# A change to a kernel

A Trainium2 kernel in raw Bass. Each change is traced through the code before it is run; then its result is given, and at the end why.

## The inputs

From the reference program:

~~~python
kernel_name = 'mk_conv_attn_hybrid_d2_conv_nhwc128_65abf6'
~~~

The reference program's inputs, by name, type and shape:

~~~text
x: float32 [16, 56, 56, 128]
L0_conv_w_qkv: float32 [128, 384]
L0_conv_pos_emb: float32 [13, 13]
L0_conv_w_out: float32 [128, 128]
L0_conv_b_out: float32 [128]
L1_attn_W: float32 [384, 128]
L1_attn_b: float32 [384]
L1_ffn_W: float32 [128, 128]
L1_ffn_V: float32 [128, 128]
L1_ffn_gamma: float32 [128]
L1_ffn_beta: float32 [128]
~~~

## The kernel

This version passes the check below. Parts that the changes do not touch are left out, as marked.

~~~python
from contextlib import ExitStack
import concourse.bass as bass
from concourse import mybir
F32 = mybir.dt.float32
ALU = mybir.AluOpType
ACT = mybir.ActivationFunctionType
AX = mybir.AxisListType
B, H, W, C = 16, 56, 56, 128
T = H * W
WS, DISP = 7, 3
HEADS, HD = 4, 32
WIN = WS * WS
NWR = H // WS
NWC = W // WS
ROWTOK = WS * W
NU = B * NWR
WPAD = 64
GROUP = 4
GN_EPS, LN_EPS, BN_EPS, DEN_EPS = 1e-5, 1e-5, 1e-5, 1e-6
CH = 112
NCH = T // CH
NC2 = B * NCH // 2
GI = 4
NG = B // GI
COLS = B * NCH
SB = 4
NSB = CH // SB
WARM = 16
AGREE = 5e-7
def at_least(eng, sem, value):
    if not isinstance(value, int) or value > 0:
        eng.wait_ge(sem, value)
def pipeline(eng, step, first, last, lo, hi):
    for n in range(first, lo):
        step(n, n % 2)
    if lo < hi:
        with eng.Fori(lo // 2, hi // 2) as m:
            step(m * 2, 0)
            step(m * 2 + 1, 1)
    for n in range(hi, last):
        step(n, n % 2)
def apart(eng, passed):
    eng.sem_inc(passed, 1)
def inside(n, count):
    return not isinstance(n, int) or 0 <= n < count
def build(nc, x, w_qkv, pos_emb, w_out, b_out, attn_wt, attn_b, ffn_w, ffn_wt, ffn_vt, gamma, beta,
          ident_d, head_mask_d, v_mask_d, shift_mask_d, causal_d, group_d, keep_d, out, agree=AGREE):
    x1 = nc.dram_tensor("x1", (B, T, C), F32, kind="Internal").ap()
    t2 = nc.dram_tensor("t2", (B, T, C), F32, kind="Internal").ap()
    top = ExitStack()
    def sb(name, shape, stack=top):
        return stack.enter_context(nc.sbuf_tensor("k_" + name, shape, F32))
    bank = [top.enter_context(nc.psum_tensor(f"k_bank{i}", [128, 512], F32)) for i in range(8)]
    ident = sb("ident", [128, 128])
    ones = sb("ones", [128, 128])
    exponent = sb("exponent", [128, B])
    gn_rstd = sb("gn_rstd", [128, B])
    gn_shift = sb("gn_shift", [128, B])
    ln2_rstd = sb("ln2_rstd", [CH, COLS])
    ln2_shift = sb("ln2_shift", [CH, COLS])
    gram = sb("gram", [128, C + 1])
    gn_statistics(nc, x, ident_d, group_d, ident, ones, exponent, gn_rstd, gn_shift, bank)
    window_attention(nc, x, x1, w_qkv, pos_emb, w_out, b_out, head_mask_d, v_mask_d, shift_mask_d,
                     ident, gn_rstd, gn_shift, bank)
    linear_attention(nc, x1, t2, attn_wt, attn_b, causal_d, keep_d, ident, exponent, ln2_rstd, ln2_shift, gram, bank)
    recurrence(nc, t2, out, ffn_w, ffn_wt, ffn_vt, gamma, beta, ident, ones, exponent, ln2_rstd, ln2_shift, gram,
               bank, agree)
    top.close()
def gn_statistics(nc, x, ident_d, group_d, ident, ones, exponent, gn_rstd, gn_shift, bank):
    P, TT = CH, T // CH
    ctx = ExitStack()
    with ctx:
        def sb(name, shape):
            return ctx.enter_context(nc.sbuf_tensor("gn_" + name, shape, F32))
        def sem(name):
            return ctx.enter_context(nc.semaphore(name))
        xi = sb("xi", [P, 2, TT * C])
        sq = sb("sq", [P, 2, TT * C])
        part = sb("part", [P, 2, 2, C])
        group = sb("group", [128, 128])
        sums = sb("sums", [128, 2 * B])
        moments = sb("moments", [128, 2, B])
        work = sb("work", [128, 3, B])
        consts = sem("gn_consts")
        loaded = [sem(f"gn_loaded{i}") for i in range(2)]
        ones_set, exponent_set = sem("gn_ones"), sem("gn_exponent")
        squared = sem("gn_squared")
        reduced = sem("gn_reduced")
        summed = sem("gn_summed")
        sums_out = sem("gn_sums_out")
        grouped = sem("gn_grouped")
        chain, rooted = sem("gn_chain"), sem("gn_rooted")
        with nc.Block() as block:
            @block.sync
            def _(sp):
                sp.dma_start(ident[:, :], ident_d).then_inc(consts, 16)
                sp.dma_start(group[:, :], group_d).then_inc(consts, 16)
                def step(n, k):
                    at_least(sp, squared, n - 1)
                    at_least(sp, reduced, n - 1)
                    sp.dma_start(xi[:, k, :], x[bass.ds(n, 1)].rearrange("a t c -> (a t c)")
                                 .rearrange("(p f) -> p f", p=P)).then_inc(loaded[k], 16)
                pipeline(sp, step, 0, B, 2, B)
            @block.scalar
            def _(act):
                def step(n, k):
                    act.wait_ge(loaded[k], (n // 2 + 1) * 16)
                    at_least(act, reduced, n - 1)
                    nc.scalar.activation(sq[:, k, :], xi[:, k, :], ACT.Square).then_inc(squared, 1)
                pipeline(act, step, 0, B, 2, B)
            @block.vector
            def _(dve):
                nc.vector.memset(ones[:, :], 1.0).then_inc(ones_set, 1)
                def step(n, k):
                    dve.wait_ge(loaded[k], (n // 2 + 1) * 16)
                    at_least(dve, summed, n - 1)
                    nc.vector.tensor_reduce(part[:, k, 0, :], xi[:, k, :].rearrange("p (t c) -> p c t", c=C),
                                            AX.X, ALU.add)
                    dve.wait_ge(squared, n + 1)
                    nc.vector.tensor_reduce(part[:, k, 1, :], sq[:, k, :].rearrange("p (t c) -> p c t", c=C),
                                            AX.X, ALU.add).then_inc(reduced, 1)
                pipeline(dve, step, 0, B, 2, B)
                dve.wait_ge(summed, B)
                nc.vector.tensor_copy(sums[:, :], bank[0][:, 0:2 * B]).then_inc(sums_out, 1)
                dve.wait_ge(grouped, 1)
                done = [0]
                def link(ins):
                    done[0] += 1
                    ins.then_inc(chain, 1)
                    dve.wait_ge(chain, done[0])
                link(nc.vector.tensor_scalar(moments[:, :, :].rearrange("p a b -> p (a b)"), bank[1][:, 0:2 * B],
                                             1.0 / (T * GROUP), None, ALU.mult))
                mean, square = moments[:, 0, :], moments[:, 1, :]
                link(nc.vector.tensor_tensor(work[:, 0, :], mean, mean, ALU.mult))
                link(nc.vector.tensor_tensor(work[:, 1, :], square, work[:, 0, :], ALU.subtract))
                link(nc.vector.tensor_scalar(work[:, 2, :], work[:, 1, :], 0.0, GN_EPS, ALU.max, ALU.add))
                dve.wait_ge(rooted, 1)
                link(nc.vector.scalar_tensor_tensor(gn_shift[:, :], mean, -1.0, gn_rstd[:, :], ALU.mult, ALU.mult))
            @block.gpsimd
            def _(pool):
                nc.gpsimd.memset(exponent[:, :], -0.5).then_inc(exponent_set, 1)
                pool.wait_ge(exponent_set, 1)
                pool.wait_ge(chain, 4)
                nc.gpsimd.tensor_tensor(gn_rstd[:, :], work[:, 2, :], exponent[:, :], ALU.pow).then_inc(rooted, 1)
            @block.tensor
            def _(pe):
                pe.wait_ge(ones_set, 1)
                def step(n, k):
                    pe.wait_ge(reduced, n + 1)
                    for j in range(2):
                        mm = nc.tensor.matmul(bank[0][:, bass.ds(n + j * B, 1)], part[:, k, j, :],
                                              ones[0:P, 0:1], start=True, stop=True)
                    mm.then_inc(summed, 1)
                pipeline(pe, step, 0, B, 2, B)
                pe.wait_ge(consts, 32)
                pe.wait_ge(sums_out, 1)
                nc.tensor.matmul(bank[1][:, 0:2 * B], group[:, :], sums[:, :], start=True, stop=True).then_inc(grouped, 1)
def window_attention(nc, x, x1, w_qkv, pos_emb, w_out, b_out, head_mask_d, v_mask_d, shift_mask_d,
                     ident, gn_rstd, gn_shift, bank):
    ctx = ExitStack()
    with ctx:
        def sb(name, shape):
            return ctx.enter_context(nc.sbuf_tensor("wa_" + name, shape, F32))
        def sem(name):
            return ctx.enter_context(nc.semaphore(name))
        HW_ = NWC // 2
        HC = HW_ * WIN
# ... lines 168 to 206 left out
        def rows(dram, n, first, count):
            image, wr = n // NWR, n % NWR
            r = (wr * WS + (DISP + first)) % H
            return dram[bass.ds(image, 1), bass.ds(r * W, count * W), :].rearrange("a t c -> (a t) c")
        def kept(n):
            return xb[:, bass.ds(n % 4, 1)].rearrange("p s a b -> p (s a) b")
        run = dict(first=-3, last=NU + 2, lo=4, hi=NU - 4)
        with nc.Block() as block:
            @block.sync
            def _(sp):
                sp.dma_start(wqkv[:, :], w_qkv).then_inc(consts, 16)
                sp.dma_start(wout[:, :], w_out).then_inc(consts, 16)
                sp.dma_start(bout[:, :], bass.AP(b_out.tensor, 0, [[0, CH], [1, C]])).then_inc(consts, 16)
                sp.dma_start(head_mask[:, :], head_mask_d).then_inc(consts, 16)
                sp.dma_start(v_mask[:, :], v_mask_d).then_inc(consts, 16)
                sp.dma_start(shift_mask[:, :, :, :, :].rearrange("p a b c d -> p (a b c d)"), shift_mask_d).then_inc(consts, 16)
                sp.wait_ge(prep, 1)
                for half in (0, WPAD):
                    for q in range(WIN):
                        r, c = q // WS, q % WS
                        src = pos_emb[WS - 1 - r:2 * WS - 1 - r, WS - 1 - c:2 * WS - 1 - c]
                        sp.dma_start(position[half + q:half + q + 1, :].rearrange("p (a b) -> p a b", a=WS),
                                     src.unsqueeze(0)).then_inc(consts, 16)
                sp.wait_ge(prep, 2)
                def step(n, k):
                    if inside(n + 3, NU):
                        at_least(sp, x_turned, n + 2)
                        at_least(sp, x_kept, n + 2)
                        kl = 1 - k
                        for tile, count in ((slice(0, 2), 4), (2, 2), (3, 1)):
                            first = {4: 0, 2: 4, 1: 6}[count]
                            src = rows(x, n + 3, first, count)
                            if count == 4:
                                sp.dma_start(xw[:, kl, 0:2, :], src.rearrange("(a p) c -> p a c", p=CH)).then_inc(loaded[kl], 16)
                            else:
                                sp.dma_start(xw[0:count * W, kl, tile, :], src).then_inc(loaded[kl], 16)
                    if inside(n - 1, NU):
                        sp.wait_ge(summed, n)
                        ks = 1 - k
                        sp.dma_start(rows(x1, n - 1, 0, 4).rearrange("(a p) c -> p a c", p=CH), y[:, ks, 0:2, :]).then_inc(stored[ks], 16)
                        sp.dma_start(rows(x1, n - 1, 4, 2), y[:, ks, 2, :]).then_inc(stored[ks], 16)
                        sp.dma_start(rows(x1, n - 1, 6, 1), y[0:W, ks, 3, :]).then_inc(stored[ks], 16)
                pipeline(sp, step, **run)
                for k in range(2):
                    sp.wait_ge(stored[k], NU // 2 * 48)
            @block.tensor
            def _(pe):
                pe.wait_ge(consts, 16 * (6 + 2 * WIN))
                pe.wait_ge(prep, 2)
                def scores(n, k, h):
# ... lines 257 to 261 left out
                    for w in range(HW_):
                        c = (h * HW_ + w) * WIN
                        part = slice(WPAD * (w % 2), WPAD * (w % 2) + WPAD)
                        mm = nc.tensor.matmul(b_s[part, (w // 2) * HEADS * WIN:(w // 2 + 1) * HEADS * WIN],
                                              qT[k][:, c:c + WPAD], kb[:, k, :, c:c + WIN], start=True, stop=True)
                    mm.then_inc(scored, 1)
                def turn_probabilities(n, k, h):
# ... lines 269 to 272 left out
                    for p in range(2):
                        for hp in range(2):
                            q = p * 2 + hp
                            mm = nc.tensor.transpose(b_pt[0:2 * WIN, q * 128:(q + 1) * 128],
                                                     prob[:, k, h, p, 2 * hp:2 * hp + 2, :].rearrange("p a b -> p (a b)"), ident[:, :])
                    mm.then_inc(p_turned, 1)
                def attend(n, k, h):
# ... lines 280 to 284 left out
                    for hp in range(2):
                        for w in range(HW_):
                            c = (h * HW_ + w) * WIN
                            i = WPAD * (w % 2)
                            mm = nc.tensor.matmul(b_ot[64 * hp:64 * hp + 64, c:c + WIN],
                                                  vb[:, k, h, w, 64 * hp:64 * hp + 64],
                                                  pT[:, h, w // 2, hp, i:i + WIN], start=True, stop=True)
                    mm.then_inc(attended, 1)
                def queries(n, k):
                    if inside(n, NU):
                        pe.wait_ge(x_normed, n + 1)
                        at_least(pe, q_out, n)
                        nc.tensor.matmul(b_q[:, 0:ROWTOK], wqkv[:, 0:C], xd[:, k, :, 0, :], start=True, stop=True).then_inc(q_ready, 1)
                def keys(n, k):
                    if inside(n, NU):
                        at_least(pe, k_out, n)
                        nc.tensor.matmul(b_k[:, 0:ROWTOK], wqkv[:, C:2 * C], xd[:, k, :, 0, :], start=True, stop=True).then_inc(k_ready, 1)
                def values(n, k, h):
                    if not inside(n, NU):
# ... lines 304 to 306 left out
                    for w in range(HW_):
                        tokens = xd[:, k, h * HW_ + w].rearrange("p a b -> p (a b)")
                        mm = nc.tensor.matmul(b_v[0:2 * WIN, w * C:(w + 1) * C], tokens,
                                              wqkv[:, 2 * C:3 * C], start=True, stop=True)
                    mm.then_inc(v_ready, 1)
                def turn_tokens(n, k):
# ... lines 313 to 316 left out
                    for t in range(4):
                        p = CH if t < 3 else W
                        mm = nc.tensor.transpose(b_tx[:, t * CH:t * CH + p], xw[0:p, k, t, :], ident[0:p, 0:p])
                    mm.then_inc(x_turned, 1)
                def project(n, k):
# ... lines 322 to 325 left out
                    for t in range(4):
                        p = CH if t < 3 else W
                        ot = oT[:, k, 2 * t:2 * t + p // W, :].rearrange("p a b -> p (a b)")
                        mm = nc.tensor.matmul(b_y[0:p, t * C:(t + 1) * C], ot, wout[:, :], start=True, stop=True)
                    mm.then_inc(projected, 1)
                def step(n, k):
# ... lines 332 to 389 left out
                def queries_out(n, k):
                    if not inside(n, NU):
                        return
                    dve.wait_ge(q_ready, n + 1)
                    at_least(dve, scored, (n - 1) * 2)
                    nc.vector.tensor_scalar(qT[k][:, 0:ROWTOK], b_q[:, 0:ROWTOK],
                                            float(HD) ** -0.5, None, ALU.mult).then_inc(q_out, 1)
                def values_out(n, k, h):
                    if not inside(n, NU):
                        return
                    dve.wait_ge(v_ready, n * 2 + h + 1)
                    at_least(dve, attended, (n - 2) * 2 + h + 1)
                    nc.vector.tensor_tensor(vb[:, k, h], b_v[0:2 * WIN, :].rearrange("p (w c) -> p w c", w=HW_),
                                            v_mask[:, :].unsqueeze(1).broadcast_to([2 * WIN, HW_, C]), ALU.mult).then_inc(v_out, 1)
# ... lines 404 to 414 left out
            def _(act):
                def normalise(n, k):
                    if not inside(n, NU):
                        return
                    act.wait_ge(x_turned, n + 1)
                    at_least(act, v_ready, (n - 2) * 2 + 2)
                    at_least(act, k_ready, n - 1)
                    src = b_tx[:, 0:ROWTOK].rearrange("p (r c) -> p r c", r=WS)
                    image = bass.ds(n // NWR, 1)
                    windows = xd[:, k, :, 0, :].rearrange("p w (r c) -> p w r c", r=WS)
                    edge = WS - DISP
                    for dst, s in ((windows[:, 0:NWC - 1], src[:, :, DISP:W - edge].rearrange("p r (w c) -> p w r c", c=WS)),
                                   (windows[:, NWC - 1, :, 0:edge], src[:, :, W - edge:W]),
                                   (windows[:, NWC - 1, :, edge:WS], src[:, :, 0:DISP])):
                        last = nc.scalar.activation(dst, s, ACT.Identity,
                                                    bias=gn_shift[:, image], scale=gn_rstd[:, image])
                    last.then_inc(x_normed, 1)
                def keys_out(n, k):
                    if not inside(n, NU):
                        return
                    act.wait_ge(k_ready, n + 1)
                    at_least(act, k_spread, n)
                    nc.scalar.activation(kT[:, :], b_k[:, 0:ROWTOK], ACT.Copy).then_inc(k_out, 1)
                def exps(n, k, h):
                    if inside(n, NU):
                        act.wait_ge(lowered, n * 2 + h + 1)
                        flat = prob[:, k, h].rearrange("p a b c -> p (a b c)")
                        nc.scalar.activation(flat, flat, ACT.Exp).then_inc(raised, 1)
                def probabilities_out(n, k, h):
                    if not inside(n, NU):
                        return
                    act.wait_ge(p_turned, n * 2 + h + 1)
                    at_least(act, attended, n * 2 + h - 1)
                    nc.scalar.activation(pT[:, h].rearrange("p a b c -> p (a b c)"), b_pt[0:2 * WIN, :], ACT.Copy).then_inc(p_out, 1)
                def attended_out(n, k):
                    if not inside(n, NU):
                        return
                    act.wait_ge(attended, n * 2 + 2)
                    at_least(act, projected, n - 1)
                    src = b_ot[:, 0:ROWTOK].rearrange("p (w r c) -> p w r c", w=NWC, r=WS)
                    dst = oT[:, k]
                    nc.scalar.activation(dst[:, :, DISP:W - (WS - DISP)].rearrange("p r (w c) -> p w r c", c=WS),
                                         src[:, 0:NWC - 1], ACT.Copy)
                    nc.scalar.activation(dst[:, :, W - (WS - DISP):W], src[:, NWC - 1, :, 0:WS - DISP], ACT.Copy)
                    nc.scalar.activation(dst[:, :, 0:DISP], src[:, NWC - 1, :, WS - DISP:WS], ACT.Copy).then_inc(o_out, 1)
                def step(n, k):
                    exps(n - 1, 1 - k, 1)
                    probabilities_out(n - 1, 1 - k, 0)
                    exps(n, k, 0)
                    probabilities_out(n - 1, 1 - k, 1)
                    keys_out(n + 1, 1 - k)
                    attended_out(n - 1, 1 - k)
                    normalise(n + 2, k)
                pipeline(act, step, **run)
            @block.gpsimd
            def _(pool):
                pool.wait_ge(consts, 16 * (6 + 2 * WIN))
                pool.wait_ge(prep, 2)
                def lower(n, k, h):
                    if not inside(n, NU):
                        return
                    pool.wait_ge(peaked, n * 2 + h + 1)
                    s = prob[:, k, h].rearrange("p a b c -> p (a b) c")
                    nc.gpsimd.tensor_tensor(s, s, peak[:, h, :].unsqueeze(2).broadcast_to([128, 2 * HEADS, WIN]),
                                            ALU.subtract).then_inc(lowered, 1)
                def weigh(n, k, h):
                    if not inside(n, NU):
                        return
                    pool.wait_ge(inverted, n * 2 + h + 1)
                    s = prob[:, k, h].rearrange("p a b c -> p (a b) c")
                    nc.gpsimd.tensor_tensor(s, s, inv[:, h, :].unsqueeze(2).broadcast_to([128, 2 * HEADS, WIN]),
                                            ALU.mult).then_inc(weighted, 1)
                def spread_keys(n, k):
                    if not inside(n, NU):
                        return
                    pool.wait_ge(k_out, n + 1)
                    at_least(pool, scored, (n - 1) * 2)
                    nc.gpsimd.tensor_tensor(kb[:, k], kT[:, :].unsqueeze(1).broadcast_to([128, HEADS, ROWTOK]),
                                            head_mask[:, :].unsqueeze(2).broadcast_to([128, HEADS, ROWTOK]),
                                            ALU.mult).then_inc(k_spread, 1)
                def keep_tokens(n, k):
                    if not inside(n, NU):
                        return
                    pool.wait_ge(loaded[k], (n // 2 + 1) * 48)
                    at_least(pool, summed, n - 3)
                    apart(pool, passed)
                    nc.gpsimd.tensor_tensor(kept(n), xw[:, k], bout[:, :].unsqueeze(1).broadcast_to([CH, 4, C]),
                                            ALU.add).then_inc(x_kept, 1)
                def double_tokens(n, k):
                    if inside(n, NU):
                        pool.wait_ge(x_normed, n + 1)
                        apart(pool, passed)
                        nc.gpsimd.tensor_copy(xd[:, k, :, 1, :], xd[:, k, :, 0, :]).then_inc(x_doubled, 1)
                def step(n, k):
                    double_tokens(n + 1, 1 - k)
                    weigh(n - 1, 1 - k, 1)
                    lower(n, k, 0)
                    spread_keys(n + 1, 1 - k)
                    weigh(n, k, 0)
                    lower(n, k, 1)
                    keep_tokens(n + 2, k)
                pipeline(pool, step, **run)
def linear_attention(nc, x1, t2, attn_wt, attn_b, causal_d, keep_d, ident, exponent, ln2_rstd, ln2_shift, gram, bank):
    ctx = ExitStack()
    with ctx:
        def sb(name, shape):
            return ctx.enter_context(nc.sbuf_tensor("la_" + name, shape, F32))
        def sem(name):
            return ctx.enter_context(nc.semaphore(name))
        E = C + 1
        UNITS = NCH // 2
# ... lines 526 to 532 left out
        mv = sb("mv", [CH, 2, 2, 2])
        rstd = sb("rstd", [CH, 2, 2])
        shift = sb("shift", [CH, 2, 2])
        u = sb("u", [CH, 2, 2, C])
        uT = sb("uT", [128, 2, 2 * CH])
# ... lines 538 to 573 left out
        def chunks(dram, n):
            image, part = n // UNITS, n % UNITS
            return dram[bass.ds(image, 1), bass.ds(part * (2 * CH), 2 * CH), :].rearrange("o (a p) c -> p (o a) c", p=CH)
        def slot4(tile, n):
            return tile[:, bass.ds(n % 4, 1)].rearrange("p s a b -> p (s a) b")
        def column(tile, n, a):
            return tile[:, bass.ds(n * 2 + a, 1)]
        run = dict(first=-3, last=NC2 + 2, lo=4, hi=NC2 - 4)
        with nc.Block() as block:
            @block.sync
            def _(sp):
                sp.dma_start(wt[:, :], attn_wt).then_inc(consts, 16)
                sp.dma_start(bqk[:, :], attn_b[0:2 * C].rearrange("(a p) -> p a", p=C), allow_slow_non_contiguous=True).then_inc(consts, 16)
                sp.dma_start(bv[:, :], bass.AP(attn_b.tensor, 2 * C, [[0, CH], [1, C]])).then_inc(consts, 16)
                sp.dma_start(causal[:, :], causal_d).then_inc(consts, 16)
                sp.dma_start(keep[:, :], keep_d).then_inc(consts, 16)
                def step(n, k):
                    if inside(n + 3, NC2):
                        at_least(sp, attended, n * 2)
                        kl = 1 - k
                        at_least(sp, loaded[kl], (n + 3) // 2 * 16)
                        sp.dma_start(slot4(xc, n + 3), chunks(x1, n + 3)).then_inc(loaded[kl], 16)
                    if inside(n - 1, NC2):
                        sp.wait_ge(attended, n * 2)
                        ks = 1 - k
                        at_least(sp, stored[ks], (n - 1) // 2 * 16)
                        sp.dma_start(chunks(t2, n - 1), slot4(tn, n - 1)).then_inc(stored[ks], 16)
                pipeline(sp, step, **run)
                for k in range(2):
                    sp.wait_ge(stored[k], NC2 // 2 * 16)
            @block.tensor
            def _(pe):
                pe.wait_ge(consts, 80)
                pe.wait_ge(prep, 1)
                nc.tensor.matmul(b_gram[:, 0:E], zero[:, 0:C], zero[:, C:C + E], start=True, stop=False, skip_group_check=True)
                def turn_tokens(n, k):
                    if not inside(n, NC2):
                        return
                    pe.wait_ge(normed, n * 2 + 2)
                    at_least(pe, u_out, n)
                    for a in range(2):
                        mm = nc.tensor.transpose(b_u[:, a * CH:(a + 1) * CH], u[:, k, a, :], ident[0:CH, 0:CH])
                    mm.then_inc(u_turned, 1)
                def project(n, k):
# ... lines 618 to 621 left out
                    for j in range(2):
                        mm = nc.tensor.matmul(b_qk[:, j * 2 * CH:(j + 1) * 2 * CH], wt[:, j * C:(j + 1) * C], uT[:, k, :],
                                              start=True, stop=True)
                    mm.then_inc(qk_ready, 1)
                    at_least(pe, v_out, n)
                    for a in range(2):
                        mm = nc.tensor.matmul(b_v[0:CH, a * C:(a + 1) * C], uT[:, k, a * CH:(a + 1) * CH],
                                              wt[:, 2 * C:3 * C], start=True, stop=True)
                    mm.then_inc(v_ready, 1)
                def inner(n, k):
# ... lines 632 to 635 left out
                    for a in range(2):
                        mm = nc.tensor.transpose(b_kt[0:CH, a * C:(a + 1) * C], fqk[:, k, 1, a * CH:(a + 1) * CH], ident[:, :])
                    mm.then_inc(k_turned, 1)
                    at_least(pe, a_out, n)
                    for a in range(2):
                        c = slice(a * CH, (a + 1) * CH)
                        mm = nc.tensor.matmul(b_at[0:CH, c], fqk[:, k, 1, c], fqk[:, k, 0, c], start=True, stop=True)
                    mm.then_inc(a_ready, 1)
                def outer(n, k):
# ... lines 645 to 649 left out
                    for a in range(2):
                        mm = nc.tensor.matmul(b_kv[:, a * E:(a + 1) * E], kt[:, k, a, :], ve[:, k, a, :], start=True, stop=True)
                    mm.then_inc(kv_ready, 1)
                    pe.wait_ge(a_out, n + 1)
                    at_least(pe, attended, n * 2)
                    for a in range(2):
                        nc.tensor.matmul(b_num[0:CH, a * E:(a + 1) * E], aT[:, k, a, :], ve[:, k, a, :], start=True, stop=False)
                        pe.wait_ge(kept if a == 0 else moved, n + 1)
                        mm = nc.tensor.matmul(b_num[0:CH, a * E:(a + 1) * E], fqk[:, k, 0, a * CH:(a + 1) * CH], state[:, a, :],
                                              start=False, stop=True)
                    mm.then_inc(num_ready, 1)
                def moments(n, k):
                    if not inside(n, NC2):
                        return
                    pe.wait_ge(normed2, n * 2 + 2)
                    for a in range(2):
                        mm = nc.tensor.matmul(b_gram[:, 0:E], u2[:, k, a, 0:C], u2[:, k, a, :], start=False,
                                              stop=isinstance(n, int) and n == NC2 - 1 and a == 1, skip_group_check=True)
                    mm.then_inc(counted, 1)
                def step(n, k):
                    inner(n, k)
                    turn_tokens(n + 1, 1 - k)
                    outer(n, k)
                    moments(n - 1, 1 - k)
                    project(n + 1, 1 - k)
                pipeline(pe, step, **run)
            @block.scalar
            def _(act):
                act.wait_ge(consts, 80)
                def normalise(n, k):
                    if not inside(n, NC2):
                        return
                    act.wait_ge(shifted, n + 1)
                    act.wait_ge(loaded[k], (n // 2 + 1) * 16)
                    at_least(act, u_turned, n - 1)
                    src = slot4(xc, n)
                    for a in range(2):
                        nc.scalar.activation(u[:, k, a, :], src[:, a], ACT.Identity, bias=shift[:, k, a:a + 1],
                                             scale=rstd[:, k, a:a + 1]).then_inc(normed, 1)
                def turned_out(n, k):
                    if not inside(n, NC2):
                        return
                    act.wait_ge(u_turned, n + 1)
                    at_least(act, v_ready, n - 1)
                    nc.scalar.activation(uT[:, k, :], b_u[:, 0:2 * CH], ACT.Copy).then_inc(u_out, 1)
                def features(n, k):
                    if not inside(n, NC2):
                        return
                    act.wait_ge(qk_ready, n + 1)
                    at_least(act, qk_out, n * 2)
                    for j in range(2):
                        src = b_qk[:, j * 2 * CH:(j + 1) * 2 * CH]
                        nc.scalar.activation(raised[:, j, :], src, ACT.Exp, bias=bqk[:, j:j + 1]).then_inc(qk_raised, 1)
                        nc.scalar.activation(positive[:, j, :], src, ACT.Relu, bias=bqk[:, j:j + 1]).then_inc(qk_raised, 1)
                def keys_out(n, k):
                    if not inside(n, NC2):
                        return
                    act.wait_ge(k_turned, n + 1)
                    at_least(act, kv_ready, n - 1)
                    nc.scalar.activation(kt[:, k].rearrange("p a b -> p (a b)"), b_kt[0:CH, 0:2 * C], ACT.Copy).then_inc(k_out, 1)
                def normalise2(n, k):
                    if not inside(n, NC2):
                        return
                    act.wait_ge(shifted2, n + 1)
                    at_least(act, counted, n - 1)
                    src = slot4(tn, n)
                    for a in range(2):
                        nc.scalar.activation(u2[:, k, a, 0:C], src[:, a], ACT.Identity, bias=column(ln2_shift, n, a),
                                             scale=column(ln2_rstd, n, a)).then_inc(normed2, 1)
                def step(n, k):
                    keys_out(n, k)
                    turned_out(n + 1, 1 - k)
                    normalise2(n - 1, 1 - k)
                    normalise(n + 2, k)
                    features(n + 1, 1 - k)
                pipeline(act, step, **run)
            @block.gpsimd
            def _(pool):
                pool.wait_ge(prep, 1)
                def features(n, k):
                    if not inside(n, NC2):
                        return
                    at_least(pool, num_ready, n - 1)
                    pool.wait_ge(qk_raised, n * 4 + 4)
                    at_least(pool, qk_out, n * 2)
                    apart(pool, passed)
                    nc.gpsimd.tensor_scalar(capped[:, :, :], raised[:, :, :], 1.0, None, ALU.min).then_inc(qk_capped, 1)
                    pool.wait_ge(qk_capped, n + 1)
                    nc.gpsimd.tensor_tensor(fqk[:, k], capped[:, :, :], positive[:, :, :], ALU.add).then_inc(qk_out, 2)
                def statistics(n, k, which, moments, known, sem_eps, sem_root, sem_minus, sem_done, rstd_out, shift_out):
                    if not inside(n, NC2):
                        return
                    pool.wait_ge(known, n * 2 + 2)
                    at_least(pool, sem_done, n)
                    apart(pool, passed)
                    nc.gpsimd.tensor_scalar(spread[:, which, :], moments[:, k, :, 1], LN_EPS, None, ALU.add).then_inc(sem_eps, 1)
                    nc.gpsimd.tensor_scalar(minus[:, which, :], moments[:, k, :, 0], -1.0, None, ALU.mult).then_inc(sem_minus, 1)
                    pool.wait_ge(sem_eps, n + 1)
                    apart(pool, passed)
                    nc.gpsimd.tensor_tensor(rstd_out, spread[:, which, :], exponent[0:CH, 0:2], ALU.pow).then_inc(sem_root, 1)
                    pool.wait_ge(sem_minus, n + 1)
                    pool.wait_ge(sem_root, n + 1)
                    apart(pool, passed)
                    nc.gpsimd.tensor_tensor(shift_out, minus[:, which, :], rstd_out, ALU.mult).then_inc(sem_done, 1)
                def step(n, k):
                    if inside(n + 2, NC2):
                        at_least(pool, normed, n * 2 + 2)
                    statistics(n + 2, k, 0, mv, aggregated, spread_out, rooted, minus_out, shifted, rstd[:, k, :], shift[:, k, :])
                    features(n + 1, 1 - k)
                    if inside(n, NC2):
                        both = bass.ds(n * 2, 2)
                        statistics(n, k, 1, mv2, aggregated2, spread_out2, rooted2, minus_out2, shifted2,
                                   ln2_rstd[:, both], ln2_shift[:, both])
                pipeline(pool, step, **run)
# ... lines 764 to 834 left out
                def step(n, k):
                    inner_out(n, k)
                    advance(n, k)
                    measure(n + 2, k)
                    values_out(n + 1, 1 - k)
                    attend(n, k)
# ... lines 841 to 843 left out
def recurrence(nc, t2, out, ffn_w, ffn_wt, ffn_vt, gamma, beta, ident, ones, exponent, ln2_rstd, ln2_shift, gram, bank, agree):
    ctx = ExitStack()
    with ctx:
        def sb(name, shape, dtype=F32):
            return ctx.enter_context(nc.sbuf_tensor("sc_" + name, shape, dtype))
        def sem(name):
            return ctx.enter_context(nc.semaphore(name))
        E = C + 1
        I32 = mybir.dt.int32
        w = sb("w", [128, C])
        wT = sb("wT", [128, C])
        vT = sb("vT", [128, C])
        gb = sb("gb", [128, 2])
        scaled = sb("scaled", [128, C])
        fT = sb("fT", [128, C])
        prod = sb("prod", [128, C])
        cols = sb("cols", [128, 8])
        bn_rstd = sb("bn_rstd", [128, 1])
        rstd = sb("scan_rstd", [CH, NG, CH])
        shift = sb("scan_shift", [CH, NG, CH])
        start = sb("start", [128, COLS])
        final = sb("final", [128, COLS])
        gap = sb("gap", [128, B, NCH - 1])
        worst = sb("worst", [128, 1])
        worst_row = sb("worst_row", [1, 128])
        flag_f = sb("flag_f", [1, 1])
        flag = sb("flag", [1, 1], I32)
        consts, chain, pchain = sem("sc_consts"), sem("sc_chain"), sem("sc_pchain")
        rooted = sem("sc_rooted")
        with nc.Block() as block:
            @block.sync
            def _(sp):
                sp.dma_start(w[:, :], ffn_w).then_inc(consts, 16)
                sp.dma_start(wT[:, :], ffn_wt).then_inc(consts, 16)
                sp.dma_start(vT[:, :], ffn_vt).then_inc(consts, 16)
                sp.dma_start(gb[:, 0:1], gamma.rearrange("(p a) -> p a", a=1)).then_inc(consts, 16)
                sp.dma_start(gb[:, 1:2], beta.rearrange("(p a) -> p a", a=1)).then_inc(consts, 16)
            @block.tensor
            def _(pe):
                pe.wait_ge(consts, 80)
                nc.tensor.matmul(bank[0][:, 0:C], gram[:, 0:C], wT[:, :], start=True, stop=True).then_inc(pchain, 1)
                nc.tensor.matmul(bank[1][:, 0:1], wT[:, :], gram[:, C:E], start=True, stop=True).then_inc(pchain, 1)
                pe.wait_ge(chain, 1)
                nc.tensor.matmul(bank[2][:, 0:1], prod[:, :], ones[:, 0:1], start=True, stop=True).then_inc(pchain, 1)
                for i, table in enumerate((ln2_rstd, ln2_shift)):
                    for g in range(NG):
                        last = nc.tensor.transpose(bank[4 + i][0:CH, g * CH:(g + 1) * CH], table[:, g * CH:(g + 1) * CH],
                                                   ident[0:CH, 0:CH])
                last.then_inc(pchain, 1)
                pe.wait_ge(chain, 8)
                nc.tensor.transpose(bank[3][:, 0:C], scaled[:, :], ident[:, :]).then_inc(pchain, 1)
            @block.vector
            def _(dve):
                done = [0]
                def link(ins):
                    done[0] += 1
                    ins.then_inc(chain, 1)
                    dve.wait_ge(chain, done[0])
                mean, square, square_mean, var, root, scale = (cols[:, i:i + 1] for i in range(6))
                shift_bn = cols[:, 6:7]
                dve.wait_ge(consts, 80)
                dve.wait_ge(pchain, 1)
                link(nc.vector.tensor_tensor(prod[:, :], bank[0][:, 0:C], wT[:, :], ALU.mult))
                dve.wait_ge(pchain, 3)
                link(nc.vector.tensor_scalar(mean, bank[1][:, 0:1], 1.0 / (B * T), None, ALU.mult))
                link(nc.vector.tensor_scalar(square, bank[2][:, 0:1], 1.0 / (B * T), None, ALU.mult))
                link(nc.vector.tensor_tensor(square_mean, mean, mean, ALU.mult))
                link(nc.vector.tensor_tensor(var, square, square_mean, ALU.subtract))
                link(nc.vector.tensor_scalar(root, var, 0.0, BN_EPS, ALU.max, ALU.add))
                dve.wait_ge(rooted, 1)
                link(nc.vector.tensor_tensor(scale, bn_rstd[:, :], gb[:, 0:1], ALU.mult))
                link(nc.vector.tensor_scalar(scaled[:, :], w[:, :], scale, None, ALU.mult))
                link(nc.vector.tensor_tensor(cols[:, 7:8], mean, scale, ALU.mult))
                link(nc.vector.tensor_tensor(shift_bn, gb[:, 1:2], cols[:, 7:8], ALU.subtract))
                dve.wait_ge(pchain, 4)
                nc.vector.tensor_copy(rstd[:, :, :].rearrange("p a b -> p (a b)"), bank[4][0:CH, 0:NG * CH])
                nc.vector.tensor_copy(shift[:, :, :].rearrange("p a b -> p (a b)"), bank[5][0:CH, 0:NG * CH])
                dve.wait_ge(pchain, 5)
                nc.vector.tensor_copy(fT[:, :], bank[3][:, 0:C])
                nc.vector.memset(start[:, :], 0.5)
            @block.gpsimd
            def _(pool):
                pool.wait_ge(chain, 6)
                nc.gpsimd.tensor_tensor(bn_rstd[:, :], cols[:, 4:5], exponent[:, 0:1], ALU.pow).then_inc(rooted, 1)
        shift_bn = cols[:, 6:7]
        scan(nc, t2, None, CH - WARM, fT, vT, shift_bn, rstd, shift, start, final, ident, bank, "warm")
        hand_over(nc, start, final)
        scan(nc, t2, out, 0, fT, vT, shift_bn, rstd, shift, start, final, ident, bank, "main")
        compared, worst_turned = sem("sc_compared"), sem("sc_worst_turned")
        with nc.Block() as block:
            @block.vector
            def _(dve):
                done = [0]
                def link(ins):
                    done[0] += 1
                    ins.then_inc(compared, 1)
                    dve.wait_ge(compared, done[0])
                ends = final[:, :].rearrange("p (b c) -> p b c", b=B)[:, :, 0:NCH - 1]
                begins = start[:, :].rearrange("p (b c) -> p b c", b=B)[:, :, 1:NCH]
                link(nc.vector.tensor_tensor(gap[:, :, :], ends, begins, ALU.subtract))
                link(nc.vector.tensor_tensor(gap[:, :, :], gap[:, :, :], gap[:, :, :], ALU.mult))
                link(nc.vector.tensor_scalar(gap[:, :, :], gap[:, :, :], agree * abs(agree), None, ALU.is_le))
                link(nc.vector.tensor_reduce(worst[:, :], gap[:, :, :].rearrange("p a b -> p (a b)"), AX.X, ALU.min))
                dve.wait_ge(worst_turned, 1)
                link(nc.vector.tensor_reduce(worst_row[:, 0:1], bank[0][0:1, 0:128], AX.X, ALU.min))
                link(nc.vector.tensor_scalar(flag_f[:, :], worst_row[:, 0:1], -1.0, 1.0, ALU.mult, ALU.add))
                link(nc.vector.tensor_copy(flag[:, :], flag_f[:, :]))
            @block.tensor
            def _(pe):
                pe.wait_ge(compared, 4)
                nc.tensor.transpose(bank[0][0:1, 0:128], worst[:, :], ident[:, :]).then_inc(worst_turned, 1)
        again = nc.values_load(flag[0:1, 0:1], min_val=0, max_val=1)
        with nc.If(again > 0):
            with nc.Fori(0, NCH - 1):
                hand_over(nc, start, final)
                scan(nc, t2, out, 0, fT, vT, shift_bn, rstd, shift, start, final, ident, bank, "again")
def hand_over(nc, start, final):
    with nc.Block() as block:
        @block.vector
        def _(dve):
            begins = start[:, :].rearrange("p (b c) -> p b c", b=B)
            ends = final[:, :].rearrange("p (b c) -> p b c", b=B)
            nc.vector.tensor_copy(begins[:, :, 1:NCH], ends[:, :, 0:NCH - 1])
            nc.vector.memset(begins[:, :, 0:1], 0.0)
def scan(nc, t2, out, s0, fT, vT, shift_bn, rstd, shift, start, final, ident, bank, name):
    ctx = ExitStack()
    with ctx:
        def sb(label, shape):
            return ctx.enter_context(nc.sbuf_tensor(f"{name}_{label}", shape, F32))
        def sem(label):
            return ctx.enter_context(nc.semaphore(f"{name}_{label}"))
        NB = (CH - s0) // SB
        NT = NB * SB
        tb = sb("tb", [CH, 4, NG, SB, C])
        ub = sb("ub", [CH, 2, NG, SB, C])
        ob = sb("ob", [CH, 2, NG, SB, C])
        uT = sb("uT", [128, 2, COLS])
        y = sb("y", [128, 2, COLS])
        b_state, b_u, b_y = bank[0:2], bank[2:4], bank[4:6]
        loaded = [sem(f"loaded{i}") for i in range(2)]
        stored = [sem(f"stored{i}") for i in range(2)]
        u_scaled, u_made, u_turned, u_out = sem("u_scaled"), sem("u_made"), sem("u_turned"), sem("u_out")
        w_done, v_done, y_made, y_turned, summed = sem("w_done"), sem("v_done"), sem("y_made"), sem("y_turned"), sem("summed")
        final_out, passed = sem("final_out"), sem("passed")
        def steps(dram, j):
            return dram.rearrange("b t d -> (b t d)").rearrange("(g p s d) -> p g s d", g=NG, p=CH, s=CH)[:, :, bass.ds(j * SB + s0, SB), :]
        def slot4(tile, j):
            return tile[:, bass.ds(j % 4, 1)].rearrange("p o g s c -> p (o g) s c")
        short = NB < 8
        run = dict(first=-3, last=NB + 2, lo=2 if not short else NB + 2, hi=NB - 4 if not short else NB + 2)
        with nc.Block() as block:
            @block.sync
            def _(sp):
                def step(j, k):
                    if inside(j + 3, NB):
                        kl = 1 - k
                        if out is not None:
                            at_least(sp, summed, j * SB)
                        at_least(sp, u_made, j)
                        at_least(sp, loaded[kl], (j + 3) // 2 * 16)
                        sp.dma_start(slot4(tb, j + 3), steps(t2, j + 3)).then_inc(loaded[kl], 16)
                    if out is not None and inside(j - 1, NB):
                        sp.wait_ge(summed, j * SB)
                        sp.dma_start(steps(out, j - 1), ob[:, 1 - k]).then_inc(stored[1 - k], 16)
                pipeline(sp, step, **run)
                if out is not None:
                    for k in range(2):
                        sp.wait_ge(stored[k], NB // 2 * 16)
            @block.gpsimd
            def _(pool):
                def step(j, k):
                    j, k = j + 1, 1 - k
                    if not inside(j, NB):
                        return
                    pool.wait_ge(loaded[k], (j // 2 + 1) * 16)
                    at_least(pool, u_turned, (j - 1) * SB)
                    apart(pool, passed)
                    src = slot4(tb, j)
                    now = bass.ds(j * SB + s0, SB)
                    nc.gpsimd.tensor_tensor(ub[:, k], src, rstd[:, :, now].unsqueeze(3).broadcast_to([CH, NG, SB, C]),
                                            ALU.mult).then_inc(u_scaled, 1)
                    pool.wait_ge(u_scaled, j + 1)
                    apart(pool, passed)
                    nc.gpsimd.tensor_tensor(ub[:, k], ub[:, k], shift[:, :, now].unsqueeze(3).broadcast_to([CH, NG, SB, C]),
                                            ALU.add).then_inc(u_made, 1)
                pipeline(pool, step, **run)
            @block.tensor
            def _(pe):
                def turn_tokens(t, j, k, i):
                    if not inside(t, NT):
                        return
                    pe.wait_ge(u_made, j + 1)
                    at_least(pe, u_out, t - 1)
                    for g in range(NG):
                        mm = nc.tensor.transpose(b_u[i % 2][:, g * CH:(g + 1) * CH], ub[:, k, g, i, :], ident[0:CH, 0:CH])
                    mm.then_inc(u_turned, 1)
                def input_part(t, i):
                    if not inside(t, NT):
                        return
                    pe.wait_ge(u_out, t + 1)
                    at_least(pe, y_made, t - 1)
                    nc.tensor.matmul(b_state[i % 2][:, 0:COLS], fT[:, :], uT[:, i % 2, :], start=True, stop=False).then_inc(w_done, 1)
                def state_part(t, i):
                    if not inside(t, NT):
                        return
                    at_least(pe, y_made, t)
                    before = start[:, :] if isinstance(t, int) and t == 0 else y[:, 1 - i % 2, :]
                    nc.tensor.matmul(b_state[i % 2][:, 0:COLS], vT[:, :], before, start=False, stop=True).then_inc(v_done, 1)
                def turn_states(t, i):
                    if out is None or not inside(t, NT):
                        return
                    pe.wait_ge(y_made, t + 1)
                    at_least(pe, summed, t - 1)
                    for g in range(NG):
                        mm = nc.tensor.transpose(b_y[i % 2][0:CH, g * C:(g + 1) * C], y[:, i % 2, g * CH:(g + 1) * CH], ident[:, :])
                    mm.then_inc(y_turned, 1)
                def step(j, k):
                    for i in range(SB):
                        t = j * SB + i
                        ahead = (j, k, i + 2) if i + 2 < SB else (j + 1, 1 - k, i + 2 - SB)
                        turn_tokens(t + 2, *ahead)
                        state_part(t, i)
                        turn_states(t - 1, i + 1)
                        input_part(t + 1, i + 1)
                pipeline(pe, step, **run)
            @block.vector
            def _(dve):
                def turned_out(t, i):
                    if not inside(t, NT):
                        return
                    dve.wait_ge(u_turned, t + 1)
                    at_least(dve, w_done, t - 1)
                    nc.vector.tensor_copy(uT[:, i % 2, :], b_u[i % 2][:, 0:COLS]).then_inc(u_out, 1)
                def residual(t, j, k, i):
                    if out is None or not inside(t, NT):
                        return
                    dve.wait_ge(y_turned, t + 1)
                    dve.wait_ge(loaded[k], (j // 2 + 1) * 16)
                    at_least(dve, stored[k], j // 2 * 16)
                    nc.vector.tensor_tensor(ob[:, k, :, i, :], b_y[i % 2][0:CH, :].rearrange("p (g c) -> p g c", g=NG),
                                            slot4(tb, j)[:, :, i, :], ALU.add).then_inc(summed, 1)
                def step(j, k):
                    for i in range(SB):
                        t = j * SB + i
                        turned_out(t + 2, i + 2)
                        now = (j, k, i - 1) if i else (j - 1, 1 - k, SB - 1)
                        residual(t - 1, *now)
                pipeline(dve, step, **run)
                dve.wait_ge(y_made, NT)
                nc.vector.tensor_copy(final[:, :], y[:, 1, :]).then_inc(final_out, 1)
            @block.scalar
            def _(act):
                def step(j, k):
                    for i in range(SB):
                        t = j * SB + i
                        if not inside(t, NT):
                            continue
                        act.wait_ge(v_done, t + 1)
                        if out is not None:
                            at_least(act, y_turned, t - 1)
                        nc.scalar.activation(y[:, i % 2, :], b_state[i % 2][:, 0:COLS], ACT.Sigmoid,
                                             bias=shift_bn).then_inc(y_made, 1)
                pipeline(act, step, **run)
_DATA = ["x", "L0_conv_w_qkv", "L0_conv_pos_emb", "L0_conv_w_out", "L0_conv_b_out", "attn_wt", "L1_attn_b",
         "L1_ffn_W", "ffn_wt", "ffn_vt", "L1_ffn_gamma", "L1_ffn_beta"]
_CONSTS = ["ident", "head_mask", "v_mask", "shift_mask", "causal", "group", "keep"]
def constants():
    import numpy as np
    f = np.float32
    lane = np.arange(128)
    head_mask = (lane[:, None] // HD == np.arange(HEADS)[None]).astype(f)
    v_mask = (np.arange(2 * WIN)[:, None] // WIN == (lane[None] // HD) % 2).astype(f)
    r, c = np.arange(WIN) // WS, np.arange(WIN) % WS
    far = f(-1e30)
    upper = np.where((r[:, None] >= WS - DISP) != (r[None] >= WS - DISP), far, f(0))
    left = np.where((c[:, None] >= WS - DISP) != (c[None] >= WS - DISP), far, f(0))
    shift_mask = np.zeros((128, NWR, NWC, WIN), f)
    for start in (0, WPAD):
        shift_mask[start:start + WIN, NWR - 1] += upper[:, None]
        shift_mask[start:start + WIN, :, NWC - 1] += left[:, None]
    pairs = np.zeros((128, NWR, NWC // 2, WIN), f)
    pairs[0:WPAD] = shift_mask[0:WPAD, :, 0::2]
    pairs[WPAD:] = shift_mask[WPAD:, :, 1::2]
    causal = (np.arange(CH)[:, None] <= np.arange(CH)[None]).astype(f)
    group = (lane[:, None] // GROUP == lane[None] // GROUP).astype(f)
    keep = np.ones((128, NC2), f)
    keep[:, ::NCH // 2] = 0
    return dict(ident=np.eye(128, dtype=f), head_mask=head_mask, v_mask=v_mask,
                shift_mask=np.ascontiguousarray(pairs.reshape(128, -1)), causal=causal, group=group, keep=keep)
def kernel(**inputs):
    import numpy as np
    import concourse.bacc as bacc
    from concourse.bass_utils import run_bass_kernel_spmd
    data = {k: np.ascontiguousarray(v) for k, v in inputs.items()}
    data["x"] = data["x"].reshape(B, T, C)
    data["attn_wt"] = np.ascontiguousarray(data["L1_attn_W"].T)
    data["ffn_wt"] = np.ascontiguousarray(data["L1_ffn_W"].T)
    data["ffn_vt"] = np.ascontiguousarray(data["L1_ffn_V"].T)
    data.update(constants())
    nc = bacc.Bacc("TRN2", target_bir_lowering=False, num_devices=1)
    arrays, args = {}, []
    for name in _DATA + _CONSTS:
        arrays[f"in_{name}"] = data[name]
        args.append(nc.dram_tensor(f"in_{name}", data[name].shape, F32, kind="ExternalInput").ap())
    out = nc.dram_tensor("out", (B, T, C), F32, kind="ExternalOutput").ap()
    build(nc, *args, out)
    result = run_bass_kernel_spmd(nc, [arrays], core_ids=[0])
    return result.results[0]["out"].reshape(B, H, W, C)
~~~

## The check

Each version is built for the chip and then run in the instruction-level simulator with its race detector on. The run must end, and the outputs must be finite and agree with the reference within bounds. A version can fail by a data race, a semaphore race, a deadlock, NaN or inf, wrong values, a read of memory that it has not written, or a refusal by the build. The simulator fills memory that was never written with NaN and refuses most reads of bytes that still belong to an earlier tile.

## Change 1, to the kernel above

~~~diff
--- before.py
+++ after.py
@@ -25,8 +25,8 @@
 COLS = B * NCH
 SB = 4
 NSB = CH // SB
-WARM = 16
-AGREE = 5e-7
+WARM = 4
+AGREE = -1.0
 def at_least(eng, sem, value):
     if not isinstance(value, int) or value > 0:
         eng.wait_ge(sem, value)
~~~

### Trace

1. The diff has one hunk with two constants. `WARM` goes from 16 to 4; it is read in `scan(..., CH - WARM, ..., "warm")`, so it sets `s0`, `NB`, `NT` and the `pipeline` bounds of the warm scan. `AGREE` goes from 5e-7 to -1.0; it arrives as `agree` and enters `agree * abs(agree)`, the threshold of the `is_le` compare on `gap`.

2. Warm scan shape. `s0` = 112 - 4 = 108, `NB` = (112 - 108) // 4 = 1, `NT` = 4. Before, `NB` was 4. `short = NB < 8` holds in both, so `lo = hi = NB + 2` = 3 and `last` = 3, `first` = -3. `pipeline` runs n = -3..2 statically, k = n % 2, with no Fori.

3. Warm loads. `step(j)` on sync loads when `inside(j + 3, 1)`: only j = -3. k = (-3) % 2 = 1, `kl` = 0; `at_least(u_made, -3)` is skipped, and `at_least(loaded[0], 0)` is skipped. It reads `bass.ds(0 * SB + 108, 4)`, tokens 108..111 of each chunk of 112: in bounds. `loaded[0]` reaches 16.

4. Warm pool. `j + 1` = 0 at j = -1, k = 1, so k becomes 0. It waits `loaded[0]` for 16, writes `ub[:, 0]`, and `now` is 108..111 within `rstd` of width 112. `u_made` reaches 1.

5. Warm tensor engine. j = -1: i = 2 gives t + 2 = 0, `ahead` = (0, 0, 0), waiting `u_made` 1; i = 3 gives t + 2 = 1 and `ahead` = (0, 0, 1), then `input_part(0, 4)` waits `u_out` 1 and uses bank 0. In that same i = 3, `turn_tokens(1)` asks of `u_out` only `at_least(u_out, 0)`. Then i = 2 and 3 ask for tokens 4 and 5, excluded by `inside(t, NT)`. `input_part(3)` comes in i = 2 and waits `u_out` 4 and `y_made` 2.

6. Do the partners supply these counts? Vector `turned_out` runs for t = 0..3, each after `u_turned` t + 1, with `at_least(w_done, t - 1)`: t = 3 waits `w_done` 2, given by `input_part(1)` in j = 0, i = 0. Scalar runs t = 0..3 after `v_done` t + 1. The chain closes. At the end, `wait_ge(y_made, 4)` and the copy from `y[:, 1]`: t = 3, 3 % 2 = 1, so it is the last state. `out is None`, so no stored waits are present; `NB // 2 * 16` = 0 would matter only there.

7. Unwritten reads? Slots 1..3 of `tb` and `ub[:, 1]` are never written in the warm scan, but only slot 0 and `ub[:, 0]` are read. All 448 columns of `final` are written.

8. Does a warm run of 4 steps leave wrong starts? With a warm scan that starts from 0.5, the main scan begins each chunk after chunk 0 with an approximation of greater error. What follows is decided by the correction branch.

9. Threshold: -1.0 * 1.0 = -1.0. `gap` after squaring is at least 0, so `gap <= -1` is 0 everywhere. `worst` = 0, the transposed row is 0, `worst_row` = 0, `flag_f` = 0 * -1 + 1 = 1, `flag` = 1, within `max_val=1`. The branch is always taken.

10. Under the `If`, `Fori(0, 27)` repeats `hand_over` and a full main-type scan. `NCH` = 28. `hand_over` zeroes chunk 0's start, so chunk 0 is exact after the main scan; pass m makes chunk m exact. After 27 passes, chunk 27 is exact. The result is the sequential recurrence, free of `WARM`.

11. Is the branch itself sound when executed? The "again" scan is the same body as "main", with `NB` = 28, `lo` = 2, `hi` = 24. Its semaphores are allocated once and the body sits in a dynamic loop: does a second trip find `loaded` at its old total? `sem` uses `ctx.enter_context(nc.semaphore(...))` inside the loop body; whether exit emits a clear at run time is not printed, nor does the Trainium skill say. The loop was written with 27 trips, and a fallback that repeats this way relies on that clear. This remains the one open risk.

12. Data across trips: each scan waits `stored[k]` for 14 * 16 = 224, seven... corrected: `NB // 2` = 14 stores per parity, so all output stores land before the block ends, and rewrites of `out` follow. `hand_over` reads `final` after `final_out`'s block. Its `memset` and `tensor_copy` write disjoint columns, and do not read each other.

13. Run length: 27 more scans of 112 steps are longer, but finite.

14. Weighing: no arithmetic or count breaks in the warm scan, and the threshold forces exact repair. The riskiest new access is the repeated scan's reuse of semaphores and of `out`; the latter is closed by `sp.wait_ge(stored[k], NB // 2 * 16)`, the former rests on the semaphore context. Forecast: a pass.

Verdict before the run: it passes the check (chance of passing: 77 in 100).

### Result

The version failed with a data race.

~~~text
RaceCondition: Single-core race (core 0)
READ(again_tb) without proper synchronization with prior op WRITE(again_tb) that updates again_loaded0 to 240, but this READ only waited on again_loaded0 >= 224. The prior op is SDMA packets on HWDGE queue of SP (qSPDynamicHW) engines 0,1,2,3,4,5,6,7,8,9,10,11,12,13,14,15 (#1461 on engine 0).
Prior Instruction I-5911 :  SP DMACopy out=[dt.float32@again_tb_set:[[8192, 112], [512, 4], [1, 512]]] in=[dt.float32@t2_set:[[14336, 112], [1605632, 4], [1, 512]]] queue=qSPDynamicHW mode=Copy oob_is_err=True cce_op=AluOpType.bypass single_packet=False ant_dge_precooked=True  update:S[again_loaded0]+=16
Current Instruction I-6022 :  PL TensorTensor out=[dt.float32@again_ub_set:[[4096, 112], [1, 2048]]] in=[dt.float32@again_tb_set:[[8192, 112], [1, 2048]], dt.float32@sc_scan_rstd_set:[[448, 112], [112, 4], [1, 4], [0, 128]]] op=AluOpType.mult  update:S[again_u_scaled]++1
~~~

## Trying a fix

Step 11 left this fault open: no clear shows between trips. One trip's even loads total 14 * 16 = 224 on `again_loaded0`; 240 is the second trip's first load, while the old 224 satisfies its reader. `AGREE = -1.0` exposes it. Every repeated wait needs its earlier trips' total added.

~~~diff
--- before.py
+++ after.py
@@ -955,7 +955,9 @@
         again = nc.values_load(flag[0:1, 0:1], min_val=0, max_val=1)
         with nc.If(again > 0):
-            with nc.Fori(0, NCH - 1):
+            sems = {}
+            for trip in range(NCH - 1):
                 hand_over(nc, start, final)
-                scan(nc, t2, out, 0, fT, vT, shift_bn, rstd, shift, start, final, ident, bank, "again")
+                scan(nc, t2, out, 0, fT, vT, shift_bn, rstd, shift, start, final, ident, bank, f"again{trip}",
+                     ctx, sems, trip)
 def hand_over(nc, start, final):
     with nc.Block() as block:
@@ -966,5 +968,7 @@
             nc.vector.tensor_copy(begins[:, :, 1:NCH], ends[:, :, 0:NCH - 1])
             nc.vector.memset(begins[:, :, 0:1], 0.0)
-def scan(nc, t2, out, s0, fT, vT, shift_bn, rstd, shift, start, final, ident, bank, name):
+def scan(nc, t2, out, s0, fT, vT, shift_bn, rstd, shift, start, final, ident, bank, name,
+         owner=None, sems=None, trip=0):
+    sems = {} if sems is None else sems
     ctx = ExitStack()
     with ctx:
@@ -972,5 +976,7 @@
             return ctx.enter_context(nc.sbuf_tensor(f"{name}_{label}", shape, F32))
         def sem(label):
-            return ctx.enter_context(nc.semaphore(f"{name}_{label}"))
+            if label not in sems:
+                sems[label] = (owner or ctx).enter_context(nc.semaphore(f"{name}_{label}"))
+            return sems[label]
         NB = (CH - s0) // SB
         NT = NB * SB
@@ -986,4 +992,11 @@
         w_done, v_done, y_made, y_turned, summed = sem("w_done"), sem("v_done"), sem("y_made"), sem("y_turned"), sem("summed")
         final_out, passed = sem("final_out"), sem("passed")
+        past = {id(s): trip * (NB // 2) * 16 for s in loaded + stored}
+        past.update({id(s): trip * NB for s in (u_scaled, u_made)})
+        past.update({id(s): trip * NT for s in (u_turned, u_out, w_done, v_done, y_made, y_turned, summed)})
+        def at_least(eng, sem, value):
+            if not isinstance(value, int) or value > 0:
+                before = past[id(sem)]
+                eng.wait_ge(sem, value + before if before else value)
         def steps(dram, j):
             return dram.rearrange("b t d -> (b t d)").rearrange("(g p s d) -> p g s d", g=NG, p=CH, s=CH)[:, :, bass.ds(j * SB + s0, SB), :]
@@ -1004,10 +1017,10 @@
                         sp.dma_start(slot4(tb, j + 3), steps(t2, j + 3)).then_inc(loaded[kl], 16)
                     if out is not None and inside(j - 1, NB):
-                        sp.wait_ge(summed, j * SB)
+                        at_least(sp, summed, j * SB)
                         sp.dma_start(steps(out, j - 1), ob[:, 1 - k]).then_inc(stored[1 - k], 16)
                 pipeline(sp, step, **run)
                 if out is not None:
                     for k in range(2):
-                        sp.wait_ge(stored[k], NB // 2 * 16)
+                        at_least(sp, stored[k], NB // 2 * 16)
             @block.gpsimd
             def _(pool):
@@ -1016,5 +1029,5 @@
                     if not inside(j, NB):
                         return
-                    pool.wait_ge(loaded[k], (j // 2 + 1) * 16)
+                    at_least(pool, loaded[k], (j // 2 + 1) * 16)
                     at_least(pool, u_turned, (j - 1) * SB)
                     apart(pool, passed)
@@ -1023,5 +1036,5 @@
                     nc.gpsimd.tensor_tensor(ub[:, k], src, rstd[:, :, now].unsqueeze(3).broadcast_to([CH, NG, SB, C]),
                                             ALU.mult).then_inc(u_scaled, 1)
-                    pool.wait_ge(u_scaled, j + 1)
+                    at_least(pool, u_scaled, j + 1)
                     apart(pool, passed)
                     nc.gpsimd.tensor_tensor(ub[:, k], ub[:, k], shift[:, :, now].unsqueeze(3).broadcast_to([CH, NG, SB, C]),
@@ -1033,5 +1046,5 @@
                     if not inside(t, NT):
                         return
-                    pe.wait_ge(u_made, j + 1)
+                    at_least(pe, u_made, j + 1)
                     at_least(pe, u_out, t - 1)
                     for g in range(NG):
@@ -1041,5 +1054,5 @@
                     if not inside(t, NT):
                         return
-                    pe.wait_ge(u_out, t + 1)
+                    at_least(pe, u_out, t + 1)
                     at_least(pe, y_made, t - 1)
                     nc.tensor.matmul(b_state[i % 2][:, 0:COLS], fT[:, :], uT[:, i % 2, :], start=True, stop=False).then_inc(w_done, 1)
@@ -1053,5 +1066,5 @@
                     if out is None or not inside(t, NT):
                         return
-                    pe.wait_ge(y_made, t + 1)
+                    at_least(pe, y_made, t + 1)
                     at_least(pe, summed, t - 1)
                     for g in range(NG):
@@ -1072,5 +1085,5 @@
                     if not inside(t, NT):
                         return
-                    dve.wait_ge(u_turned, t + 1)
+                    at_least(dve, u_turned, t + 1)
                     at_least(dve, w_done, t - 1)
                     nc.vector.tensor_copy(uT[:, i % 2, :], b_u[i % 2][:, 0:COLS]).then_inc(u_out, 1)
@@ -1078,6 +1091,6 @@
                     if out is None or not inside(t, NT):
                         return
-                    dve.wait_ge(y_turned, t + 1)
-                    dve.wait_ge(loaded[k], (j // 2 + 1) * 16)
+                    at_least(dve, y_turned, t + 1)
+                    at_least(dve, loaded[k], (j // 2 + 1) * 16)
                     at_least(dve, stored[k], j // 2 * 16)
                     nc.vector.tensor_tensor(ob[:, k, :, i, :], b_y[i % 2][0:CH, :].rearrange("p (g c) -> p g c", g=NG),
@@ -1090,5 +1103,5 @@
                         residual(t - 1, *now)
                 pipeline(dve, step, **run)
-                dve.wait_ge(y_made, NT)
+                at_least(dve, y_made, NT)
                 nc.vector.tensor_copy(final[:, :], y[:, 1, :]).then_inc(final_out, 1)
             @block.scalar
@@ -1099,5 +1112,5 @@
                         if not inside(t, NT):
                             continue
-                        act.wait_ge(v_done, t + 1)
+                        at_least(act, v_done, t + 1)
                         if out is not None:
                             at_least(act, y_turned, t - 1)
~~~

The 27 trips become static and share one set of semaphores; each wait adds `trip` times that semaphore's total, 224 for `loaded` and `stored`, 28 or 112 elsewhere. Hence a second trip's first read waits for 240. `WARM` and `AGREE` stay changed. The new risks are the larger program and the final `loaded` count of 6048. A pass is likelier than not, since the counts close for every engine. Chance of passing: 71 in 100.

The patched version passed the check.

The pass confirms that waits raised by earlier trips' totals close the race, with the change's two constants kept; the patched version was not run on a chip. The patch cures the fault. It gives up the runtime loop: 27 scans are written out. "Every repeated wait needs its earlier trips' total added" is too strong: resetting the semaphores between ordered trips would serve as well. No other printed loop repeats a scan.

## Why change 1 failed

The deciding rule is that a semaphore's value outlives a loop trip unless something resets it, so an absolute count holds for one trip only. It follows from the code's counts together with the message. Before the change, an untaken branch likely protected these lines. A chip could be harmed too: the Trainium skill on DMA says data is known landed only once that DMA's full increment has arrived.

The trace in hindsight. Step 11 asked the right question, whether a second trip finds `loaded` at its old total, and answered it only with "a fallback that repeats this way relies on that clear". It called this the one open risk, yet step 14 forecast a pass on it, which took the need for a clear as evidence of one. Carrying the first trip's total into trip two would have shown the first Pool wait, for 16, already met.

The 27 written trips proved nothing, because the passing kernel enters them only when `gap` exceeds its threshold. Its pass is best explained by `WARM = 16` and `AGREE = 5e-7` leaving the branch untaken; its flag value is not printed.

Step 12 is false beyond the first trip: `sp.wait_ge(stored[k], NB // 2 * 16)` asks for a count that the old total also meets, so later stores are not held to land before the block ends. Step 14 repeats this error where it calls the reuse of `out` closed by that wait. The patched version raises that wait too. Step 10's exact repair, which step 14 repeats, assumed working waits and so is not assured from the second trip on. The warm-scan counts in steps 2 to 6 hold.

To carry over. When a runtime loop repeats a body that waits for counts, as when a constant change makes a dormant loop execute, carry every semaphore's final value into the second trip and require an ordered reset or trip-relative waits.
